# A change to a kernel

A Trainium2 kernel in Tile for eight cores. Each change is traced through the code before it is run; then its result is given, and at the end why.

## The kernel

This version passes the check below. Lines that stand in the diff are not repeated here, as marked.

~~~python
# ... lines 1 to 14 stand in the diff
NREL = 1152
WLEN = 136
# ... lines 17 to 102 stand in the diff
            mv = sm.tile([128, 2], F32, name="mv", tag="mv")
            nc.vector.bn_aggr(out=mv[:], in_=st[:])
# ... lines 105 to 233 stand in the diff
            nc.vector.tensor_tensor(out=x1[:], in0=x1[:], in1=xq[b][:], op=ALU.add)
            mv1, r1 = ln_stats(x1[:], "b")
            u = const.tile([128, 128], F32, name=f"u_{b}")
            nc.vector.tensor_scalar(out=u[:], in0=x1[:], scalar1=mv1[:, 0:1], scalar2=r1[:], op0=ALU.subtract, op1=ALU.mult)
            mv2, r2 = ln_stats(u[:], "c")
            xh = wk.tile([128, 128], BF, name="xh")
# ... lines 240 to 341 stand in the diff
            nc.vector.tensor_tensor(out=ob[:], in0=x3[:], in1=x1s[b][:], op=ALU.add)
# ... lines 343 to 348 stand in the diff
~~~

## The check

Each version is built for the chip and then run in the instruction-level simulator with its race detector on. The run must end, and the outputs must be finite and agree with the reference within bounds. A version can fail by a data race, a semaphore race, a deadlock, NaN or inf, wrong values, a read of memory that it has not written, or a refusal by the build. The simulator fills memory that was never written with NaN and refuses most reads of bytes that still belong to an earlier tile. Tile gives a tile its slot at its first write; tiles of one tag take their slots in the order in which the code first writes them, while other ready work may be reordered; a deadlock over slots is found when the kernel is built. The race detector takes semaphore waits and drains, with what follows from them, as order. Queue order serves between TensorE's matmuls and transposes, except in the row-tile case below; on another engine it does not order a compute instruction's write after an earlier compute instruction's read, whatever the distance. It also counts as data races, when nothing orders them, two engines on one PSUM bank and 32-partition quadrant, reads included; two matmuls from different row tiles of one tiling mode into one bank and quadrant; and two Pool instructions in which different Q7 cores both read or both write the same 16 partitions, the cores being counted from each operand's start partition. A wait on an engine's compute instruction covers its earlier compute instructions. Most reads of SBUF or PSUM bytes last written under another tensor's name are refused, padding included.

## Change 1, to the kernel above

~~~diff
--- before.py
+++ after.py
@@ -1,14 +1,14 @@
 import numpy as np
+import ml_dtypes
 import concourse.bass as bass
 from concourse import mybir
+from contextlib import ExitStack
 F32 = mybir.dt.float32
 BF = mybir.dt.bfloat16
-I32 = mybir.dt.int32
 U32 = mybir.dt.uint32
 ACT = mybir.ActivationFunctionType
 ALU = mybir.AluOpType
-AX = mybir.AxisListType
-H, HD, D, L, B = 16, 8, 128, 1024, 2
+H, L, B = 16, 1024, 2
 EPS = 1e-5
 SC = 1.0 / np.sqrt(8.0)
 NE, HID = 8, 512
@@ -17,86 +17,97 @@
 GROUPS = [list(range(8))]
 def input_shard_spec():
     return {}
-def _const_table():
-    t = np.zeros((128, 128 + 128 + 4 + 32 + 8), np.float32)
+def _bf_table():
+    t = np.zeros((128, 128 + 128 + 16), np.float32)
     p = np.arange(128)
     t[:, 0:128] = np.eye(128)
     t[:, 128:256] = np.eye(128)[::-1]
-    t[p, 256 + (p % 32) // 8] = 1.0
-    t[p, 260 + p // 16] = 1.0
-    t[p, 260 + 16 + 8 + p // 16] = 1.0
-    t[:, 292:300] = np.arange(8)[None, :]
+    t[p, 256 + p // 8] = 1.0
+    return t.astype(ml_dtypes.bfloat16)
+def _f32_table():
+    t = np.zeros((128, 128 + 8 + 8), np.float32)
+    p = np.arange(128)
+    t[:, 0:128] = np.eye(128)
+    t[p, 128 + p // 16] = 1.0
+    t[:, 136:144] = np.arange(8)[None, :]
     return t
 def kernel(tc, ins, outs):
     nc = tc.nc
     ins = {k: v[tuple(slice(None) for _ in v.shape)] for k, v in ins.items()}
     x = ins["L0_attn_x"]
     out = outs[0]
-    from contextlib import ExitStack
     with ExitStack() as es:
         const = es.enter_context(tc.tile_pool(name="const", bufs=1))
-        sm = es.enter_context(tc.tile_pool(name="sm", bufs=2))
+        sm = es.enter_context(tc.tile_pool(name="sm", bufs=3))
         wk = es.enter_context(tc.tile_pool(name="wk", bufs=2))
-        pp = es.enter_context(tc.tile_pool(name="pp", bufs=6))
+        pp = es.enter_context(tc.tile_pool(name="pp", bufs=16))
         dr = es.enter_context(tc.tile_pool(name="dr", bufs=1, space=bass.MemoryType.DRAM))
         psS = es.enter_context(tc.tile_pool(name="psS", bufs=2, space=bass.MemoryType.PSUM))
-        psO = es.enter_context(tc.tile_pool(name="psO", bufs=1, space=bass.MemoryType.PSUM))
-        psM = es.enter_context(tc.tile_pool(name="psM", bufs=1, space=bass.MemoryType.PSUM))
+        psO = es.enter_context(tc.tile_pool(name="psO", bufs=2, space=bass.MemoryType.PSUM))
+        psM = es.enter_context(tc.tile_pool(name="psM", bufs=2, space=bass.MemoryType.PSUM))
         pid_sp = nc.sync.partition_id()
         pid_pool = nc.gpsimd.partition_id()
-        xa, xq = [], []
-        for b in range(B):
-            t = const.tile([128, 8, 128], BF, name=f"xa{b}")
-            xa.append(t)
-            t = const.tile([128, 128], BF, name=f"xq{b}")
-            xq.append(t)
-        ctab_f = const.tile([128, 300], F32, name="ctab_f")
-        ctab = const.tile([128, 300], BF, name="ctab")
+        xa0 = const.tile([128, 8, 128], BF, name="xa0")
+        xq = [const.tile([128, 128], BF, name=f"xq{b}") for b in range(B)]
+        xk1 = const.tile([128, 128], BF, name="xk1")
+        ctab = const.tile([128, 272], BF, name="ctab")
+        ftab = const.tile([128, 144], F32, name="ftab")
         win = const.tile([128, 3, 128], BF, name="win")
-        off = const.tile([128, 2], BF, name="off")
-        shp = const.tile([128, 2], BF, name="shp")
-        amp = const.tile([128, 2], BF, name="amp")
+        kp3 = const.tile([128, 3, 2], BF, name="kp3")
         wqkv = const.tile([128, 384], BF, name="wqkv")
         wproj = const.tile([128, 128], BF, name="wproj")
         gw = const.tile([128, 8], BF, name="gw")
         w1 = const.tile([128, NE, HID], BF, name="w1")
         w2 = const.tile([128, 4, NE, 128], BF, name="w2")
         ln1 = const.tile([128, 2], BF, name="ln1")
+        ln2 = const.tile([128, 2], BF, name="ln2")
         ln2w = const.tile([128, 128], BF, name="ln2w")
         ln2b = const.tile([128, 128], BF, name="ln2b")
         gb = const.tile([128, 8], BF, name="gb")
-        tabd = nc.inline_tensor(_const_table(), name="ctabd")
-        nc.sync.dma_start(out=xa[0][:], in_=x[0].rearrange("(p k) d -> p k d", k=8))
-        nc.scalar.dma_start(out=ctab_f[:], in_=tabd[:, :])
-        nc.scalar.dma_start(out=win[:], in_=ins["L0_attn_w_in"].rearrange("(t e) d -> e t d", e=128))
+        btab = nc.inline_tensor(_bf_table(), name="btabd")
+        ftabd = nc.inline_tensor(_f32_table(), name="ftabd")
+        nc.sync.dma_start(out=xa0[:], in_=x[0].rearrange("(p k) d -> p k d", k=8))
         with nc.allow_non_contiguous_dma(reason="tiny"):
-            for t, n in ((off, "offsets"), (shp, "sharpness"), (amp, "amplitudes")):
-                nc.gpsimd.dma_start(out=t[:], in_=ins[f"L0_attn_kernel_{n}"].flatten().rearrange("(g p) -> p g", p=128))
-        for b in range(B):
-            nc.sync.dma_start(out=xq[b][:], in_=x[b, bass.ds(pid_sp * 128, 128), :])
-        nc.scalar.dma_start(out=xa[1][:], in_=x[1].rearrange("(p k) d -> p k d", k=8))
-        nc.sync.dma_start(out=wqkv[:], in_=ins["L0_ffn_w_qkv"][:, :])
+            for i, n in enumerate(("offsets", "sharpness", "amplitudes")):
+                nc.scalar.dma_start(out=kp3[:, i, :], in_=ins[f"L0_attn_kernel_{n}"].flatten().rearrange("(g p) -> p g", p=128))
+        nc.sync.dma_start(out=xq[0][:], in_=x[0, bass.ds(pid_sp * 128, 128), :])
+        nc.scalar.dma_start(out=ctab[:], in_=btab[:, :])
+        nc.sync.dma_start(out=win[:], in_=ins["L0_attn_w_in"].rearrange("(t e) d -> e t d", e=128))
+        nc.sync.dma_start(out=ftab[:], in_=ftabd[:, :])
+        nc.sync.dma_start(out=xq[1][:], in_=x[1, bass.ds(pid_sp * 128, 128), :])
+        nc.sync.dma_start(out=xk1[:], in_=x[1].rearrange("(p k) d -> p k d", k=8)[:, bass.ds(pid_sp, 1), :].rearrange("p o d -> p (o d)"))
+        nc.sync.dma_start(out=wqkv[:], in_=ins["L0_ffn_w_qkv"])
         with nc.allow_non_contiguous_dma(reason="tiny"):
             nc.sync.dma_start(out=ln1[:, 0:1], in_=ins["L0_ffn_ln1_w"].unsqueeze(1))
             nc.sync.dma_start(out=ln1[:, 1:2], in_=ins["L0_ffn_ln1_b"].unsqueeze(1))
-        nc.sync.dma_start(out=wproj[:], in_=ins["L0_ffn_w_proj"][:, :])
-        nc.sync.dma_start(out=gw[:], in_=ins["L0_ffn_gate_w"][:, :])
+            nc.sync.dma_start(out=ln2[:, 0:1], in_=ins["L0_ffn_ln2_w"].unsqueeze(1))
+            nc.sync.dma_start(out=ln2[:, 1:2], in_=ins["L0_ffn_ln2_b"].unsqueeze(1))
+        nc.sync.dma_start(out=wproj[:], in_=ins["L0_ffn_w_proj"])
+        nc.sync.dma_start(out=gw[:], in_=ins["L0_ffn_gate_w"])
         nc.sync.dma_start(out=ln2w[:], in_=ins["L0_ffn_ln2_w"].unsqueeze(0).to_broadcast([128, 128]))
         nc.sync.dma_start(out=ln2b[:], in_=ins["L0_ffn_ln2_b"].unsqueeze(0).to_broadcast([128, 128]))
         nc.sync.dma_start(out=gb[:], in_=ins["L0_ffn_gate_b"].unsqueeze(0).to_broadcast([128, 8]))
-        nc.sync.dma_start(out=w1[:], in_=ins["L0_ffn_w1"].rearrange("e d h -> d e h"))
-        for e in range(NE):
-            nc.sync.dma_start(out=w2[:, :, e, :], in_=ins["L0_ffn_w2"][e].rearrange("(c p) d -> p c d", p=128))
-        nc.vector.tensor_copy(ctab[:], ctab_f[:])
+        def load_moe():
+            nc.sync.dma_start(out=w1[:], in_=ins["L0_ffn_w1"].rearrange("e d h -> d e h"))
+            for e in range(NE):
+                nc.sync.dma_start(out=w2[:, :, e, :], in_=ins["L0_ffn_w2"][e].rearrange("(c p) d -> p c d", p=128))
         ident = ctab[:, 0:128]
         rev = ctab[:, 128:256]
-        qmask = ctab_f[:, 256:260]
-        identf = ctab_f[:, 0:128]
-        iota8 = ctab_f[:, 292:300]
+        mask16 = ctab[:, 256:272]
+        identf = ftab[:, 0:128]
+        iota8 = ftab[:, 136:144]
         nhalf = const.tile([128, 8], F32, name="nhalf")
         nc.gpsimd.memset(nhalf[:], -0.5)
-        def rsqrt(o, v, n):
-            nc.gpsimd.tensor_tensor(out=o, in0=v, in1=nhalf[:, 0:n], op=ALU.pow)
+        nfi = const.tile([128, NREL], F32, name="nfi")
+        nc.gpsimd.iota(nfi[:], pattern=[[1, NREL]], base=0, channel_multiplier=0, allow_small_or_imprecise_dtypes=True)
+        base8 = const.tile([128, 8], F32, name="base8")
+        nc.gpsimd.iota(base8[:], pattern=[[128, 8]], base=-1023, channel_multiplier=0, allow_small_or_imprecise_dtypes=True)
+        mybase = const.tile([128, 1], F32, name="mybase")
+        nc.gpsimd.tensor_copy(mybase[:], base8[:, bass.ds(pid_pool, 1)])
+        qmask = const.tile([128, 8, 128, 2], BF, name="qmask")
+        for i in range(4):
+            nc.gpsimd.tensor_copy(
+                qmask[:, 2 * i:2 * i + 2], mask16[:, 4 * i:4 * i + 4].rearrange("p (a b) -> p a b", b=2).unsqueeze(2).to_broadcast([128, 2, 128, 2]))
         def ln_stats(src, tag):
             st = sm.tile([128, 6], F32, name="st", tag="st")
             nc.vector.bn_stats(out=st[:], in_=src)
@@ -105,129 +116,142 @@
             ve = sm.tile([128, 1], F32, name="ve", tag="ve")
             nc.vector.tensor_scalar_add(ve[:], mv[:, 1:2], EPS)
             r = sm.tile([128, 1], F32, name="r", tag="r" + tag)
-            rsqrt(r[:], ve[:], 1)
+            nc.gpsimd.tensor_tensor(out=r[:], in0=ve[:], in1=nhalf[:, 0:1], op=ALU.pow)
             return mv, r
-        nfi = const.tile([128, NREL], F32, name="nfi")
-        nc.gpsimd.iota(nfi[:], pattern=[[1, NREL]], base=0, channel_multiplier=0, allow_small_or_imprecise_dtypes=True)
-        base8 = const.tile([128, 8], F32, name="base8")
-        nc.gpsimd.iota(base8[:], pattern=[[128, 8]], base=-1023, channel_multiplier=0, allow_small_or_imprecise_dtypes=True)
-        mybase = const.tile([128, 1], F32, name="mybase")
-        nc.gpsimd.tensor_copy(mybase[:], base8[:, bass.ds(pid_pool, 1)])
         nb = const.tile([128, 2], F32, name="nb")
-        nc.vector.tensor_scalar(out=nb[:], in0=off[:], scalar1=-1.0, scalar2=mybase[:], op0=ALU.mult, op1=ALU.add)
         nsh = const.tile([128, 2], F32, name="nsh")
-        nc.vector.scalar_tensor_tensor(out=nsh[:], in0=shp[:], scalar=-1.0, in1=shp[:], op0=ALU.mult, op1=ALU.min)
         ampf = const.tile([128, 2], F32, name="ampf")
-        nc.vector.tensor_copy(ampf[:], amp[:])
-        A = const.tile([128, 2, 16], BF, name="A")
+        nc.vector.scalar_tensor_tensor(out=nsh[:], in0=kp3[:, 1, :], scalar=-1.0, in1=kp3[:, 1, :], op0=ALU.mult, op1=ALU.min)
+        nc.vector.tensor_copy(ampf[:], kp3[:, 2, :])
+        nc.vector.tensor_scalar(out=nb[:], in0=kp3[:, 0, :], scalar1=-1.0, scalar2=mybase[:], op0=ALU.mult, op1=ALU.add)
+        A = const.tile([128, 2, 8], BF, name="A")
         G = const.tile([128, 2, NREL], BF, name="G")
         for g in range(2):
-            nc.vector.tensor_scalar(out=A[:, g, :], in0=ctab_f[:, 260 + 16 * g:276 + 16 * g], scalar1=ampf[:, g:g + 1], scalar2=None, op0=ALU.mult)
+            nc.vector.tensor_scalar(out=A[:, g, :], in0=ftab[:, 128:136], scalar1=ampf[:, g:g + 1], scalar2=None, op0=ALU.mult)
+        for g in range(2):
             sq = wk.tile([128, NREL], F32, name="sq")
             nc.scalar.activation(sq[:], nfi[:], ACT.Square, bias=nb[:, g:g + 1])
             nc.scalar.activation(G[:, g, :], sq[:], ACT.Exp, scale=nsh[:, g:g + 1])
-        E16 = const.tile([16, NREL], BF, name="E16")
-        for c in range(3):
-            bp = psM.tile([16, 384], F32, name="bp", tag="m0")
+        W = const.tile([128, 8, WLEN, 2], BF, name="W")
+        def bias_tail():
+            bp = psM.tile([128, 9, 16], F32, name="bp", tag="m")
+            Gv = G[:].rearrange("p g (n c) -> p g n c", c=9)
             for g in range(2):
-                nc.tensor.matmul(bp[:], A[:, g, :], G[:, g, c * 384:(c + 1) * 384], start=(g == 0), stop=(g == 1))
-            nc.scalar.activation(E16[:, c * 384:(c + 1) * 384], bp[:], ACT.Exp)
-        Ed = dr.tile([16, NREL], BF, name="Ed")
-        nc.sync.dma_start(out=Ed[:], in_=E16[:])
-        W = []
-        for par in range(2):
-            w = const.tile([128, H, WLEN], BF, name=f"W{par}")
-            src = Ed[:, :]
-            ap = bass.AP(tensor=src.tensor, offset=src.offset + par, ap=[[8, 128], [NREL, 16], [1, WLEN if par == 0 else WLEN - 1]])
-            nc.sync.dma_start(out=w[:, :, 0:(WLEN if par == 0 else WLEN - 1)], in_=ap)
-            W.append(w)
+                for c in range(9):
+                    nc.tensor.matmul(bp[:, c, 8 * g:8 * g + 8], Gv[:, g, :, c], A[:, g, :], start=True, stop=True)
+            E = const.tile([128, 8, 9, 2], BF, name="E")
+            nc.scalar.activation(E[:].rearrange("p a c b -> p c a b"), bp[:].rearrange("p c (a b) -> p c a b", b=2), ACT.Exp)
+            Ed = dr.tile([8, NREL, 2], BF, name="Ed")
+            with nc.allow_non_contiguous_dma(reason="36 byte rows"):
+                nc.sync.dma_start(out=Ed[:].rearrange("a (p c) b -> p a (c b)", c=9), in_=E[:].rearrange("p a c b -> p a (c b)"))
+            src = Ed[:]
+            ap = bass.AP(tensor=src.tensor, offset=src.offset, ap=[[16, 128], [2 * NREL, 8], [1, 2 * WLEN]])
+            nc.sync.dma_start(out=W[:].rearrange("p a m b -> p a (m b)"), in_=ap)
         wT = const.tile([128, 3, 128], BF, name="wT")
-        tp = psM.tile([128, 3, 128], BF, name="tp", tag="m0")
+        tp = psM.tile([128, 3, 128], BF, name="tp", tag="m")
         for i in range(3):
             nc.tensor.transpose(tp[:, i, :], win[:, i, :], ident)
         nc.vector.tensor_copy(wT[:], tp[:])
         def make_qbd(qT_ps, tag):
-            q = const.tile([128, 4, 128], BF, name="qbd" + tag)
-            nc.vector.tensor_tensor(
-                out=q[:],
-                in0=qT_ps.unsqueeze(1).to_broadcast([128, 4, 128]),
-                in1=qmask.unsqueeze(2).to_broadcast([128, 4, 128]),
-                op=ALU.mult,
-            )
+            q2 = wk.tile([128, 128, 2], BF, name="q2")
+            nc.vector.tensor_copy(q2[:], qT_ps.unsqueeze(2).to_broadcast([128, 128, 2]))
+            q = const.tile([128, 8, 256], BF, name="qbd" + tag)
+            for i in range(4):
+                nc.vector.tensor_tensor(
+                    out=q[:, 2 * i:2 * i + 2, :],
+                    in0=q2[:].rearrange("p q b -> p (q b)").unsqueeze(1).to_broadcast([128, 2, 256]),
+                    in1=qmask[:, 2 * i:2 * i + 2].rearrange("p a q b -> p a (q b)"),
+                    op=ALU.mult,
+                )
             return q
-        def attention(kt_of, v_of, qbd, bias, tag):
+        def attention(kt_of, v_of, qbd, bias, res):
             o = psO.tile([128, H, 9], F32, name="o", tag="o")
             for kt in range(8):
                 ktile = kt_of(kt)
                 vt = v_of(kt)
                 for half in range(2):
-                    s = psS.tile([128, 8, 128], F32, name="s", tag="s")
+                    s = psS.tile([128, 4, 256], F32, name="s", tag="s")
                     for gg in range(2):
-                        g = 2 * half + gg
-                        nc.tensor.matmul(
-                            s[:, 4 * gg:4 * gg + 4, :], ktile[32 * g:32 * g + 32, :], qbd[32 * g:32 * g + 32, :, :],
-                            start=True, stop=True,
-                        )
-                    p = pp.tile([128, 8, 128], BF, name="p", tag="p")
-                    nc.scalar.activation(p[:], s[:], ACT.Exp, scale=float(SC))
+                        a = 4 * half + 2 * gg
+                        nc.tensor.matmul(s[:, 2 * gg:2 * gg + 2, :], ktile, qbd[:, a:a + 2, :], start=True, stop=True)
+                    p = pp.tile([128, 4, 128, 2], BF, name="p", tag="p")
+                    nc.scalar.activation(p[:].rearrange("p a q b -> p a (q b)"), s[:], ACT.Exp, scale=float(SC))
                     if bias:
                         sh = 7 - kt
-                        wv = W[sh % 2][:, 8 * half:8 * half + 8, (sh - sh % 2):(sh - sh % 2) + 128]
-                        nc.vector.tensor_tensor(out=p[:], in0=p[:], in1=wv, op=ALU.mult)
+                        nc.vector.tensor_tensor(out=p[:], in0=p[:], in1=W[:, 4 * half:4 * half + 4, sh:sh + 128, :], op=ALU.mult)
                     for hh in range(8):
                         h = 8 * half + hh
                         nc.tensor.matmul(
-                            o[:, h, :], p[:, hh, :], vt[:, h, :],
+                            o[:, h, :], p[:, hh // 2, :, hh % 2], vt[:, h, :],
                             start=(kt == 0 and h == 0), stop=(kt == 7 and h == 15), skip_group_check=True,
                         )
+                    yield
             li = sm.tile([128, H], F32, name="li")
             nc.vector.reciprocal(li[:], o[:, :, 8])
-            att = wk.tile([128, 128], F32, name="att")
+            att = wk.tile([128, 128], F32 if bias else BF, name="att")
             nc.vector.tensor_tensor(
                 out=att[:].rearrange("p (h d) -> p h d", d=8), in0=o[:, :, 0:8],
                 in1=li[:].unsqueeze(2).to_broadcast([128, H, 8]), op=ALU.mult,
             )
-            return att
-        def prep1(b):
-            st = wk.tile([128, 9, 6], F32, name="pst")
-            mv = wk.tile([128, 9, 2], F32, name="pmv")
-            for k in range(9):
-                src = xa[b][:, k, :] if k < 8 else xq[b][:]
-                nc.vector.bn_stats(out=st[:, k, :], in_=src)
+            res.append(att)
+        def prep_xT(srcs, mats, pool_apply):
+            n = len(srcs)
+            st = wk.tile([128, 3, 6], F32, name="pst")
+            mv = wk.tile([128, 3, 2], F32, name="pmv")
+            for k in range(n):
+                nc.vector.bn_stats(out=st[:, k, :], in_=srcs[k])
+            for k in range(n):
                 nc.vector.bn_aggr(out=mv[:, k, :], in_=st[:, k, :])
-            rs = wk.tile([128, 9], F32, name="prs")
-            ve = wk.tile([128, 9], F32, name="pve")
-            nc.vector.tensor_scalar_add(ve[:], mv[:, :, 1], EPS)
-            nc.gpsimd.tensor_tensor(out=rs[:, 0:8], in0=ve[:, 0:8], in1=nhalf[:], op=ALU.pow)
-            nc.gpsimd.tensor_tensor(out=rs[:, 8:9], in0=ve[:, 8:9], in1=nhalf[:, 0:1], op=ALU.pow)
-            xT = wk.tile([128, 9, 128], BF, name="xT")
-            for grp in ((0, 1, 2, 3, 4, 5, 6, 7), (8,)):
-                tpx = psM.tile([128, len(grp), 128], BF, name="tpx", tag="m0")
-                for n, k in enumerate(grp):
-                    xn = wk.tile([128, 128], BF, name="xn")
-                    src = xa[b][:, k, :] if k < 8 else xq[b][:]
-                    nc.vector.tensor_scalar(out=xn[:], in0=src, scalar1=mv[:, k, 0:1], scalar2=rs[:, k:k + 1], op0=ALU.subtract, op1=ALU.mult)
-                    nc.tensor.transpose(tpx[:, n, :], xn[:], rev if k < 8 else ident)
-                nc.vector.tensor_copy(xT[:, grp[0]:grp[-1] + 1, :], tpx[:])
-            KT = const.tile([128, 8, 128], BF, name=f"KT{b}")
-            Vx = const.tile([128, 8, H, 9], BF, name=f"Vx{b}")
-            nc.gpsimd.memset(Vx[:, :, :, 8:9], 1.0)
-            qp = psM.tile([128, 128], F32, name="qp", tag="m0")
-            nc.tensor.matmul(qp[:], wT[:, 2, :], xT[:, 8, :], start=True, stop=True)
-            qbd = make_qbd(qp[:], f"1{b}")
-            for c in range(2):
-                kp = psM.tile([128, 4, 128], F32, name="kp", tag="m1")
-                nc.tensor.matmul(kp[:], wT[:, 0, :], xT[:, 4 * c:4 * c + 4, :], start=True, stop=True)
-                nc.vector.tensor_copy(KT[:, 4 * c:4 * c + 4, :], kp[:])
-                vp = psM.tile([128, 4, 128], F32, name="vp", tag="m2")
-                for j in range(4):
-                    nc.tensor.matmul(vp[:, j, :], xT[:, 4 * c + j, :], wT[:, 1, :], start=True, stop=True)
-                nc.vector.tensor_copy(Vx[:, 4 * c:4 * c + 4, :, 0:8], vp[:].rearrange("p k (h d) -> p k h d", d=8))
-            return KT, Vx, qbd
-        x1s, us, pays, evs, qb2 = [], [], [], [], []
-        for b in range(B):
-            KT, Vx, qbd = prep1(b)
-            att = attention(lambda kt: KT[:, kt, :], lambda kt: Vx[:, kt, :, :], qbd, True, f"a{b}")
+            rs = wk.tile([128, 3], F32, name="prs")
+            ve = wk.tile([128, 3], F32, name="pve")
+            nc.vector.tensor_scalar_add(ve[:, 0:n], mv[:, 0:n, 1], EPS)
+            nc.gpsimd.tensor_tensor(out=rs[:, 0:n], in0=ve[:, 0:n], in1=nhalf[:, 0:n], op=ALU.pow)
+            tpx = psM.tile([128, 3, 128], BF, name="tpx", tag="m")
+            xT = wk.tile([128, 3, 128], BF, name="xT", bufs=3)
+            for k in range(n):
+                xn = wk.tile([128, 128], BF, name="xn", bufs=3)
+                eng = nc.gpsimd if pool_apply else nc.vector
+                eng.tensor_scalar(out=xn[:], in0=srcs[k], scalar1=mv[:, k, 0:1], scalar2=rs[:, k:k + 1], op0=ALU.subtract, op1=ALU.mult)
+                nc.tensor.transpose(tpx[:, k, :], xn[:], mats[k])
+            nc.vector.tensor_copy(xT[:, 0:n, :], tpx[:, 0:n, :])
+            return xT
+        KT0 = const.tile([128, 8, 128], BF, name="KT0")
+        Vx0 = const.tile([128, 8, H, 9], BF, name="Vx0")
+        nc.gpsimd.memset(Vx0[:, :, :, 8:9], 1.0)
+        pay = []
+        for i in range(3):
+            t = const.tile([128, 272], BF, name=f"pay{i}")
+            nc.gpsimd.memset(t[:, 128:272].rearrange("p (h d) -> p h d", d=9)[:, :, 8:9], 1.0)
+            pay.append(t)
+        ev = [const.tile([128, 8, 272], BF, name=f"ev{i}") for i in range(3)]
+        def kv0(xT, i0, kts):
+            n = len(kts)
+            kv = psM.tile([128, 4, 128], F32, name="kv", tag="m")
+            nc.tensor.matmul(kv[:, 0:n, :], wT[:, 0, :], xT[:, i0:i0 + n, :], start=True, stop=True)
+            for j in range(n):
+                nc.tensor.matmul(kv[:, 2 + j, :], xT[:, i0 + j, :], wT[:, 1, :], start=True, stop=True)
+            nc.vector.tensor_copy(KT0[:, kts[0]:kts[0] + n, :], kv[:, 0:n, :])
+            nc.vector.tensor_copy(Vx0[:, kts[0]:kts[0] + n, :, 0:8], kv[:, 2:2 + n, :].rearrange("p k (h d) -> p k h d", d=8))
+        def kvq_pay(i, kT_lhs, kT_rhs, v_lhs, v_rhs, q_lhs, q_rhs, tag):
+            kv = psM.tile([128, 3, 128], F32, name="kvq", tag="m")
+            nc.tensor.matmul(kv[:, 0, :], kT_lhs, kT_rhs, start=True, stop=True)
+            nc.tensor.matmul(kv[:, 1, :], v_lhs, v_rhs, start=True, stop=True)
+            nc.tensor.matmul(kv[:, 2, :], q_lhs, q_rhs, start=True, stop=True)
+            nc.vector.tensor_copy(pay[i][:, 0:128], kv[:, 0, :])
+            nc.vector.tensor_copy(pay[i][:, 128:272].rearrange("p (h d) -> p h d", d=9)[:, :, 0:8], kv[:, 1, :].rearrange("p (h d) -> p h d", d=8))
+            with tc.collective(replica_groups=GROUPS, shared_outs=[ev[i][:]], sems=1) as cc:
+                (recv,) = cc.sems
+                inc = cc.remote_dma_broadcast_einops(ev[i][:], pay[i][:], remote_sem=recv, repeat="R p f -> S p R f")
+                cc.wait_inc(recv, inc, acquire=[ev[i][:]])
+            return make_qbd(kv[:, 2, :], tag)
+        def ev_attention(i, qbd, bias, res):
+            return attention(
+                lambda kt: ev[i][:, kt, 0:128],
+                lambda kt: ev[i][:, kt, 128:272].rearrange("p (h d) -> p h d", d=9),
+                qbd, bias, res)
+        x1s, us, qb2 = [], [], []
+        ln1f = const.tile([128, 2], F32, name="ln1f")
+        def post1(b, att):
             mv, r = ln_stats(att[:], "a")
             x1 = const.tile([128, 128], F32, name=f"x1_{b}")
             nc.vector.tensor_scalar(out=x1[:], in0=att[:], scalar1=mv[:, 0:1], scalar2=r[:], op0=ALU.subtract, op1=ALU.mult)
@@ -240,102 +264,114 @@
             nc.vector.tensor_scalar(out=xh[:], in0=u[:], scalar1=mv2[:, 0:1], scalar2=r2[:], op0=ALU.subtract, op1=ALU.mult)
             x1s.append(x1)
             us.append(u)
-            tpu = psM.tile([128, 128], BF, name="tpu", tag="m0")
+            tpu = psM.tile([128, 128], BF, name="tpu", tag="m")
             nc.tensor.transpose(tpu[:], xh[:], ident)
-            ln1f = const.tile([128, 2], F32, name=f"ln1f{b}")
-            nc.vector.tensor_copy(ln1f[:], ln1[:])
             xnT = wk.tile([128, 128], BF, name="xnT")
             nc.vector.tensor_scalar(out=xnT[:], in0=tpu[:], scalar1=ln1f[:, 0:1], scalar2=ln1f[:, 1:2], op0=ALU.mult, op1=ALU.add)
-            pay = const.tile([128, 272], BF, name=f"pay{b}")
-            nc.gpsimd.memset(pay[:, 128:272].rearrange("p (h d) -> p h d", d=9)[:, :, 8:9], 1.0)
-            kp = psM.tile([128, 128], F32, name="kp2", tag="m1")
-            nc.tensor.matmul(kp[:], wqkv[:, 128:256], xnT[:], start=True, stop=True)
-            nc.vector.tensor_copy(pay[:, 0:128], kp[:])
-            vp = psM.tile([128, 128], F32, name="vp2", tag="m2")
-            nc.tensor.matmul(vp[:], xnT[:], wqkv[:, 256:384], start=True, stop=True)
-            nc.vector.tensor_copy(pay[:, 128:272].rearrange("p (h d) -> p h d", d=9)[:, :, 0:8], vp[:].rearrange("p (h d) -> p h d", d=8))
-            qp = psM.tile([128, 128], F32, name="qp2", tag="m0")
-            nc.tensor.matmul(qp[:], wqkv[:, 0:128], xnT[:], start=True, stop=True)
-            qb2.append(make_qbd(qp[:], f"2{b}"))
-            ev = const.tile([128, 8, 272], BF, name=f"ev{b}")
-            with tc.collective(replica_groups=GROUPS, shared_outs=[ev[:]], sems=1) as cc:
-                (recv,) = cc.sems
-                inc = cc.remote_dma_broadcast_einops(ev[:], pay[:], remote_sem=recv, repeat="R p f -> S p R f")
-                cc.wait_inc(recv, inc, acquire=[ev[:]])
-            evs.append(ev)
-        for b in range(B):
-            ev = evs[b]
-            att = attention(
-                lambda kt: ev[:, kt, 0:128],
-                lambda kt: ev[:, kt, 128:272].rearrange("p (h d) -> p h d", d=9),
-                qb2[b], False, f"m{b}")
-            attb = wk.tile([128, 128], BF, name="attb")
-            nc.vector.tensor_copy(attb[:], att[:])
-            tpy = psM.tile([128, 128], BF, name="tpy", tag="m0")
-            nc.tensor.transpose(tpy[:], attb[:], ident)
+            qb2.append(kvq_pay(1 + b, wqkv[:, 128:256], xnT[:], xnT[:], wqkv[:, 256:384], wqkv[:, 0:128], xnT[:], f"2{b}"))
+        gwc = const.tile([128, 8], F32, name="gwc")
+        gbias = const.tile([128, 8], F32, name="gbias")
+        def gate_consts():
+            ln2f = const.tile([128, 2], F32, name="ln2f")
+            nc.vector.tensor_copy(ln2f[:], ln2[:])
+            gws = wk.tile([128, 8], F32, name="gws")
+            nc.vector.tensor_scalar(out=gws[:], in0=gw[:], scalar1=ln2f[:, 0:1], scalar2=None, op0=ALU.mult)
+            mean1 = const.tile([128, 128], F32, name="mean1")
+            nc.gpsimd.memset(mean1[:], 1.0 / 128)
+            bcol = wk.tile([128, 128], F32, name="bcol")
+            nc.vector.tensor_copy(bcol[:], ln2f[:, 1:2].to_broadcast([128, 128]))
+            gwf = wk.tile([128, 8], F32, name="gwf")
+            nc.vector.tensor_copy(gwf[:], gw[:])
+            cp = psM.tile([128, 2, 8], F32, name="cp", tag="m")
+            nc.tensor.matmul(cp[:, 0, :], mean1[:], gws[:], start=True, stop=True)
+            nc.tensor.matmul(cp[:, 1, :], bcol[:], gwf[:], start=True, stop=True)
+            nc.vector.tensor_tensor(out=gwc[:], in0=gws[:], in1=cp[:, 0, :], op=ALU.subtract)
+            nc.vector.tensor_tensor(out=gbias[:], in0=gb[:], in1=cp[:, 1, :], op=ALU.add)
+        def tail(b, att, last):
+            tpy = psM.tile([128, 128], BF, name="tpy", tag="m")
+            nc.tensor.transpose(tpy[:], att[:], ident)
             yT = wk.tile([128, 128], BF, name="yT")
             nc.vector.tensor_copy(yT[:], tpy[:])
-            pj = psM.tile([128, 128], F32, name="pj", tag="m1")
+            yield
+            pj = psM.tile([128, 128], F32, name="pj", tag="m")
             nc.tensor.matmul(pj[:], yT[:], wproj[:], start=True, stop=True)
             x2 = wk.tile([128, 128], F32, name="x2")
             nc.vector.tensor_tensor(out=x2[:], in0=pj[:], in1=us[b][:], op=ALU.add)
+            tpf = psM.tile([128, 128], F32, name="tpf", tag="m")
+            nc.tensor.transpose(tpf[:], x2[:], identf)
             mv, r = ln_stats(x2[:], "d")
-            xf = wk.tile([128, 128], F32, name="xf")
-            nc.vector.tensor_scalar(out=xf[:], in0=x2[:], scalar1=mv[:, 0:1], scalar2=r[:], op0=ALU.subtract, op1=ALU.mult)
-            nc.vector.tensor_tensor(out=xf[:], in0=xf[:], in1=ln2w[:], op=ALU.mult)
-            nc.vector.tensor_tensor(out=xf[:], in0=xf[:], in1=ln2b[:], op=ALU.add)
-            xfb = wk.tile([128, 128], BF, name="xfb")
-            nc.vector.tensor_copy(xfb[:], xf[:])
-            tpf = psM.tile([128, 128], F32, name="tpf", tag="m0")
-            nc.tensor.transpose(tpf[:], xf[:], identf)
             xfT = wk.tile([128, 128], F32, name="xfT")
             nc.vector.tensor_copy(xfT[:], tpf[:])
-            gwf = const.tile([128, 8], F32, name=f"gwf{b}")
-            nc.vector.tensor_copy(gwf[:], gw[:])
-            lg = psM.tile([128, 8], F32, name="lg", tag="m1")
-            nc.tensor.matmul(lg[:], xfT[:], gwf[:], start=True, stop=True)
+            lg = psM.tile([128, 8], F32, name="lg", tag="m")
+            nc.tensor.matmul(lg[:], xfT[:], gwc[:], start=True, stop=True)
+            yield
+            xf = wk.tile([128, 128], F32, name="xf")
             lgs = wk.tile([128, 8], F32, name="lgs")
-            nc.vector.tensor_tensor(out=lgs[:], in0=lg[:], in1=gb[:], op=ALU.add)
+            nc.vector.scalar_tensor_tensor(out=lgs[:], in0=lg[:], scalar=r[:], in1=gbias[:], op0=ALU.mult, op1=ALU.add)
             mx = wk.tile([128, 8], F32, name="mx")
             nc.vector.max(out=mx[:], in_=lgs[:])
+            nc.vector.tensor_scalar(out=xf[:], in0=x2[:], scalar1=mv[:, 0:1], scalar2=r[:], op0=ALU.subtract, op1=ALU.mult)
             ix = wk.tile([128, 8], U32, name="ix")
             nc.vector.max_index(out=ix[:], in_max=mx[:], in_values=lgs[:])
+            nc.vector.tensor_tensor(out=xf[:], in0=xf[:], in1=ln2w[:], op=ALU.mult)
             ixf = wk.tile([128, 1], F32, name="ixf")
             nc.vector.tensor_copy(ixf[:], ix[:, 0:1])
+            xfb = wk.tile([128, 128], BF, name="xfb")
+            nc.vector.tensor_tensor(out=xfb[:], in0=xf[:], in1=ln2b[:], op=ALU.add)
             oh = wk.tile([128, 8], F32, name="oh")
             nc.vector.tensor_scalar(out=oh[:], in0=iota8, scalar1=ixf[:], scalar2=None, op0=ALU.is_equal)
             dg = wk.tile([128, 8, 128], BF, name="dg")
             for e in range(8):
-                nc.vector.tensor_scalar(out=dg[:, e, :], in0=ident, scalar1=oh[:, e:e + 1], scalar2=None, op0=ALU.mult)
+                if last and e % 3 == 2:
+                    nc.scalar.activation(dg[:, e, :], ident, ACT.Copy, scale=oh[:, e:e + 1])
+                else:
+                    nc.vector.tensor_scalar(out=dg[:, e, :], in0=ident, scalar1=oh[:, e:e + 1], scalar2=None, op0=ALU.mult)
+            yield
             xm = wk.tile([128, 8, 128], BF, name="xm")
             for c in range(2):
-                xmp = psM.tile([128, 4, 128], F32, name="xmp", tag="m2")
+                xmp = psM.tile([128, 4, 128], F32, name="xmp", tag="m")
                 nc.tensor.matmul(xmp[:], xfb[:], dg[:, 4 * c:4 * c + 4, :], start=True, stop=True)
-                nc.vector.tensor_copy(xm[:, 4 * c:4 * c + 4, :], xmp[:])
+                if last and c == 0:
+                    nc.scalar.copy(xm[:, 4 * c:4 * c + 4, :], xmp[:])
+                else:
+                    nc.vector.tensor_copy(xm[:, 4 * c:4 * c + 4, :], xmp[:])
+            yield
             hT = wk.tile([128, 4, 128], BF, name="hT")
-            hp = psM.tile([128, 4, 128], F32, name="hp", tag="m0")
+            hp = psM.tile([128, 4, 128], F32, name="hp", tag="m")
             for c in range(4):
                 for e in range(8):
                     nc.tensor.matmul(hp[:, c, :], w1[:, e, 128 * c:128 * c + 128], xm[:, e, :], start=(e == 0), stop=(e == 7))
-            hsq = wk.tile([128, 4, 128], F32, name="hsq")
-            nc.scalar.activation(hsq[:], hp[:], ACT.Square)
-            C0 = float(np.sqrt(2.0 / np.pi))
-            nc.vector.tensor_scalar(out=hsq[:], in0=hsq[:], scalar1=C0 * 0.044715, scalar2=C0, op0=ALU.mult, op1=ALU.add)
-            nc.vector.tensor_tensor(out=hsq[:], in0=hp[:], in1=hsq[:], op=ALU.mult)
-            th = wk.tile([128, 4, 128], F32, name="th")
-            nc.scalar.activation(th[:], hsq[:], ACT.Tanh)
-            nc.vector.scalar_tensor_tensor(out=hT[:], in0=th[:], scalar=1.0, in1=hp[:], op0=ALU.add, op1=ALU.mult)
+                yield
+            if last:
+                for c in range(2):
+                    nc.scalar.activation(hT[:, 2 * c:2 * c + 2, :], hp[:, 2 * c:2 * c + 2, :], ACT.Gelu_apprx_tanh)
+                hs = 1.0
+            else:
+                C0 = float(np.sqrt(2.0 / np.pi))
+                hb = wk.tile([128, 4, 128], F32, name="hb")
+                nc.vector.tensor_copy(hb[:], hp[:])
+                hsq = wk.tile([128, 4, 128], F32, name="hsq")
+                nc.vector.tensor_tensor(out=hsq[:], in0=hb[:], in1=hb[:], op=ALU.mult)
+                nc.vector.tensor_scalar(out=hsq[:], in0=hsq[:], scalar1=C0 * 0.044715, scalar2=C0, op0=ALU.mult, op1=ALU.add)
+                nc.vector.tensor_tensor(out=hsq[:], in0=hb[:], in1=hsq[:], op=ALU.mult)
+                yield
+                th = wk.tile([128, 4, 128], F32, name="th")
+                nc.scalar.activation(th[:], hsq[:], ACT.Tanh)
+                nc.vector.scalar_tensor_tensor(out=hT[:], in0=th[:], scalar=1.0, in1=hb[:], op0=ALU.add, op1=ALU.mult)
+                hs = 0.5
+            yield
             ym = wk.tile([128, 8, 128], BF, name="ym")
             for half in range(2):
-                yp = psM.tile([128, 4, 128], F32, name="yp", tag=f"m{1 + half}")
+                yp = psM.tile([128, 4, 128], F32, name="yp", tag="m")
                 for c in range(4):
                     nc.tensor.matmul(yp[:], hT[:, c, :], w2[:, c, 4 * half:4 * half + 4, :], start=(c == 0), stop=(c == 3))
                 nc.vector.tensor_tensor(out=ym[:, 4 * half:4 * half + 4, :], in0=yp[:], in1=oh[:, 4 * half:4 * half + 4].unsqueeze(2).to_broadcast([128, 4, 128]), op=ALU.mult)
-            ys = psM.tile([128, 128], F32, name="ys", tag="m0")
+                yield
+            ys = psM.tile([128, 128], F32, name="ys", tag="m")
             for e in range(8):
                 nc.tensor.matmul(ys[:], ident, ym[:, e, :], start=(e == 0), stop=(e == 7))
             x3 = wk.tile([128, 128], F32, name="x3")
-            nc.vector.scalar_tensor_tensor(out=x3[:], in0=ys[:], scalar=0.5, in1=x2[:], op0=ALU.mult, op1=ALU.add)
+            nc.vector.scalar_tensor_tensor(out=x3[:], in0=ys[:], scalar=hs, in1=x2[:], op0=ALU.mult, op1=ALU.add)
             mv, r = ln_stats(x3[:], "e")
             nc.vector.tensor_scalar(out=x3[:], in0=x3[:], scalar1=mv[:, 0:1], scalar2=r[:], op0=ALU.subtract, op1=ALU.mult)
             ob = const.tile([128, 128], BF, name=f"ob{b}")
@@ -343,6 +379,54 @@
             og = const.tile([128, 8, 128], BF, name=f"og{b}")
             with tc.collective(replica_groups=GROUPS, shared_outs=[og[:]], sems=1) as cc:
                 (recv,) = cc.sems
-                inc = cc.remote_dma_broadcast_einops(og[:], ob[:], remote_sem=recv, repeat="R p f -> S p R f")
+                inc = cc.remote_dma_broadcast_einops(og[:], ob[:], remote_sem=recv, repeat="R (a b) f -> S (R a) b f", sizes={"b": 8})
                 cc.wait_inc(recv, inc, acquire=[og[:]])
-            nc.sync.dma_start(out=out[b].rearrange("(r p) d -> p r d", p=128), in_=og[:])
+            nc.sync.dma_start(out=out[b].rearrange("(p k) d -> p k d", k=8), in_=og[:])
+            yield
+        def run(gen, n=None):
+            k = 0
+            while n is None or k < n:
+                try:
+                    next(gen)
+                except StopIteration:
+                    return
+                k += 1
+        xT = prep_xT([xq[0][:], xa0[:, 0, :], xa0[:, 1, :]], [ident, rev, rev], False)
+        qp = psM.tile([128, 128], F32, name="qp", tag="m")
+        nc.tensor.matmul(qp[:], wT[:, 2, :], xT[:, 0, :], start=True, stop=True)
+        kv0(xT, 1, [0, 1])
+        qbd0 = make_qbd(qp[:], "10")
+        ra = []
+        a10 = attention(lambda kt: KT0[:, kt, :], lambda kt: Vx0[:, kt, :, :], qbd0, True, ra)
+        bias_tail()
+        run(a10, 2)
+        for g in range(1, 4):
+            xT = prep_xT([xa0[:, 2 * g, :], xa0[:, 2 * g + 1, :]], [rev, rev], True)
+            kv0(xT, 0, [2 * g, 2 * g + 1])
+            run(a10, 2)
+        xT = prep_xT([xq[1][:], xk1[:]], [ident, rev], True)
+        qbd1 = kvq_pay(0, wT[:, 0, :], xT[:, 1, :], xT[:, 1, :], wT[:, 1, :], wT[:, 2, :], xT[:, 0, :], "11")
+        nc.vector.tensor_copy(ln1f[:], ln1[:])
+        load_moe()
+        run(a10)
+        rb = []
+        a11 = ev_attention(0, qbd1, True, rb)
+        run(a11, 4)
+        post1(0, ra[0])
+        run(a11, 4)
+        gate_consts()
+        run(a11)
+        rc, rd = [], []
+        a20 = ev_attention(1, qb2[0], False, rc)
+        run(a20, 2)
+        post1(1, rb[0])
+        run(a20)
+        a21 = ev_attention(2, qb2[1], False, rd)
+        run(a21, 1)
+        t0 = tail(0, rc[0], False)
+        for _ in range(14):
+            run(t0, 1)
+            run(a21, 1)
+        run(t0)
+        run(a21)
+        run(tail(1, rd[0], True))
~~~

### Trace

1. Hunks in order.
 - Imports and tables: bf16 table `[128,272]`, f32 table `[128,144]`.
 - Pools: sm 3, pp 16, psO 2, psM 2 with one tag "m".
 - Loads: `kp3` on the scalar queue, `xk1` at a runtime index, `load_moe` postponed.
 - Pool constants: `qmask [128,8,128,2]`.
 - Bias: `bias_tail` builds `E`, `Ed`, `W` in head-pair layout.
 - Attention: K=128 score matmuls against a masked `qbd`; it becomes a generator.
 - `prep_xT`, `kv0`, `kvq_pay`: batch 1 keys are shared out over cores through `ev[0]`.
 - Gate folded into `gwc`, `gbias`; `tail` is a generator with a `last` variant.
 - Output gather uses `"R (a b) f -> S (R a) b f"`; a driver interleaves the generators.

2. PSUM space. `s [128,4,256]` F32 is 4096 bytes, two banks, times 2 slots = 4. `o` is 576 bytes, one bank times 2 = 2. Tag "m" is at most 2048 bytes, one bank times 2 = 2. The total is 8 of 8. SBUF: among the large tiles are four `qbd` (16 KiB), three `ev` (12.75 KiB), w1 and w2 (16 KiB) and p (32 KiB); the whole lies well below about 208 KiB. Closed.

3. Slots of tag "m": can three be needed at once? At the start `tp` is freed by the `wT` copy and `tpx` by the `xT` copy. Then `qp` and `kv` are both live; the copies in `kv0` and `q2` free both before `bp` in `bias_tail` needs one. `kvq` lives until `make_qbd(kv[:, 2, :], tag)`, with no other "m" tile first written in between. In `tail`: tpy, pj, tpf, lg, two xmp, hp, two yp, ys; each is read without need of a tile two places later. `hp` is read by `hb` (or the Gelu) before the second `yp`. Attention generators hold no "m" tile, so interleaving adds none. No cycle.

4. Other slots. `att` has 2: the a20 write needs the a10 tile freed, and `post1(0, ra[0])` stands before it; the a21 write needs the a11 tile freed, and `post1(1, rb[0])` stands before it. `mv` has 3, and `post1` uses exactly three. The tail's "d" statistics cross a yield, but a21 allocates only `li` and `att` there. Closed.

5. Generator counts. Attention yields 16 times. `run(a10, 2)` covers kt 0, with `KT0` kts 0 and 1 written. For g=1, kts 2 and 3 are written and kt 1 runs; for g=3, kts 6 and 7 are written and kt 3 runs; `run(a10)` finishes kt 4 to 7. `ra` is filled before `ra[0]`, and `rc[0]` follows `run(a20)`. t0 yields 13 times; a21 has 1 + 14 = 15, then the bare `run(a21)` ends it and fills `rd`.

6. Are the head-pair indices right? `qbd[p,a,q,b]` is q times `mask16[p,2a+b]`, whose one lies at `p // 8`. The full K=128 product therefore keeps only head 2a+b. PV takes `p[:, hh // 2, :, hh % 2]`; for half 1, hh=5, that is local a=2, b=1, so global a=6 and head 13 = 8+5. Each score matmul is 2x256 fp32 = 2048 bytes, one bank. The earlier 32-row tiles are gone, so no row-tile conflict remains.

7. Bias. `bp[n,c,8g+j]` contracts `Gv[:, g, :, c]`, position 9n+c, with 9*128 = 1152 = NREL. Every matmul has start=True; the Trainium skill's PSUM page says such a matmul clears bits over the bank and not data, and none of these accumulates, so earlier columns survive. `Ed[a,9p+c,b]` takes `E`. `W[p,a,m,b]` reads element 16p + 2m + b: last position 8*127+135 = 1151, inside. The slice `sh:sh + 128` ends at 135 of 136. Position 8p+sh+q equals the old parity form. `bias_tail()` stands before the first `run(a10, 2)`, so W has a writer.

8. Distributed batch 1. `xk1` is rows 8p+pid, transposed with `rev` like k=pid of batch 0. `ev[0][:, S, :]` holds rank S, so kt equals the rank and `sh = 7 - kt` still fits. The arguments place K on `wT[:, 0, :]`, V on 1, Q on 2 with `xT[:, 0, :]`. Payload columns: 0 to 127, eight of each nine, and the ninth by memset: all 272 written. Each core sends before it waits on its receive, and no send depends on a later receive of its own.

9. prep_xT partial tiles: with n=2, `st`, `mv`, `ve`, `rs` and `tpx` are read only over 0:n, and `kv0(xT, 0, ...)` reads columns 0 and 1; the first call reads 1 and 2 of three. `kv[:, 2:2+n]` is written before its copy. The Pool `tensor_scalar` has only SBUF operands, all starting at partition 0, so no core crosses to another's partitions.

10. Does the move of `kernel_offsets` from gpsimd to scalar drop a cast? The DMA page ties casts to GpSimd. The old destination `off` was BF and was widened later, while the x and weight loads already went to BF through sync. A bf16 source is thus likely, though the input declaration is not printed.

11. Gate algebra. logits = r*(x2 - mean)@(w*gw) + b@gw + gb. `mean1.T @ gws` is the column mean of gws, so x2@gwc removes mean*sum(gws). `gbias` adds b@gw. `lgs` multiplies by r, then adds. Each DVE operation has one PSUM input. It agrees up to fp32 rounding. `gate_consts` runs before any tail.

12. Tail variants. Not last: C0*(hb + 0.044715 hb^3), tanh, (th+1)*hb, scale 0.5. Last: the Gelu tanh form with scale 1.0. hp groups start one after another in a bank, each finished before the next clears bits. In the last tail, ACT alone reads hp, and the two xmp tiles are in different banks, so ACT and DVE do not meet on one. `ACT.Copy` with a `[128,1]` scale is an ordinary per-partition scale.

13. Output gather. Row 8a+b of core R goes to partition 16R+a, slot b. `"(p k) d -> p k d"` with k=8 gives row 8(16R+a)+b = 128R+8a+b, correct, and all 128x8 rows are covered. Could the `(a b)` source split step partitions in a later dimension? The DMA page warns that such a pattern mis-addresses. Here the two dims merge exactly to one step of a row, count 128; how the call lowers it is not printed. This stays a residual risk.

14. Accumulation in `o`: only kt 0, h 0 starts, the other heads write disjoint columns whose bits are clear, and TensorE runs in order. A second psO slot gives a21 its own bank while a20 drains. Closed.

15. Weighing. No step ends in a certain fault. The riskiest new access is the remote write of `ob` into `og` with a split partition axis; the destination formula closes its values, leaving only its lowering and the scalar-queue load of `kp3` unseen. The forecast is a pass.

Verdict before the run: it passes the check (chance of passing: 75 in 100).

### Result

The version passed the check.

## Why change 1 passed

A near version read memory that it had not written, or went out of bounds:

~~~text
concourse.bass_interp.WorkerFailure: Worker process crashed during simulation: 1 (exit code 1), 2 (exit code 1), 3 (exit code 1), 4 (exit code 1), 5 (exit code 1), 6 (exit code 1), 7 (exit code 1), 8 (exit code 1)
Worker 1 raised RuntimeError: Attempt to read data for sbuf tensor W_188 (id: 36) accessed memory that's uninitialized
(The other workers' errors are in this exception's `raised`, and on stderr.)
~~~

From that version to this one:

~~~diff
--- before.py
+++ after.py
@@ -399,7 +399,6 @@
         ra = []
         a10 = attention(lambda kt: KT0[:, kt, :], lambda kt: Vx0[:, kt, :, :], qbd0, True, ra)
-        run(a10, 1)
         bias_tail()
-        run(a10, 1)
+        run(a10, 2)
         for g in range(1, 4):
             xT = prep_xT([xa0[:, 2 * g, :], xa0[:, 2 * g + 1, :]], [rev, rev], True)
~~~

The first trip of `a10` is where this could most easily have broken. Each half of biased attention multiplies `p` by `W[:, 4 * half:4 * half + 4, sh:sh + 128, :]`, and `W` is written only by the last `dma_start` in `bias_tail()`. The name `a10` is bound earlier, but a generator body traces nothing until `run` calls `next`, so the code order that counts is that of the `run` calls. Here `bias_tail()` precedes `run(a10, 2)`. Tile, which tracks dependencies from the order in which instructions are traced, therefore makes the multiply wait for that load.

The near version called `run(a10, 1)` first. That traced half 0 of `kt` 0, whose multiply reads `W[:, 0:4, 7:135, :]` with no earlier write to depend on. Its message names `W_188` as uninitialized, and those moved calls are the only difference between the two versions. The rule comes from the code's trace order and the message: a dependency on a write exists only if the write is traced before the read. The loaded range is also sufficient. `WLEN` is 136 positions, the slice stops at 135, and the last `Ed` position is 8*127+135 = 1151 of 1152. What the near version would do on a chip was not run.

The trace in hindsight. The forecast was right. Step 7 decided it with "`bias_tail()` stands before the first `run(a10, 2)`, so W has a writer"; step 15 ranked the `og` gather as riskier.

Step 4 is false in "a21 allocates only `li` and `att` there". At the yield after `lg`, a21 writes an `s` and a `p` tile; `li` and `att` come only after its 16th yield, in the bare `run(a21)`. The conclusion stands, since neither uses the `mv` or `r` tags.

Step 10 guessed at the dtype of the `kernel_*` inputs, whose declarations are not printed, and step 13 left the lowering of `(a b)` open. The pass settles the first, since the Trainium skill's DMA page says that a cast in a DMA issued off the GpSimd queue is refused at build time; it settles the second for the simulator only.

To carry over. When a kernel builder is turned into a generator, follow the `run` calls instead of the line that creates it, and check that every tile its first steps read has its writer traced before the first `next`.
